# A change to a kernel

A Trainium2 kernel in raw Bass. Each change is traced through the code before it is run; then its result is given, and at the end why.

## The kernel

This version passes the check below. Parts that the changes do not touch are left out, as marked.

~~~python
import concourse.bass as bass
from concourse import mybir
from contextlib import ExitStack
def attention_layers(nc, x, ctx_nat, ctx_tr, self_mask, ctx_mask, front, dec, out):
    f32, i32 = mybir.dt.float32, mybir.dt.int32
    ALU, ACT, AX = mybir.AluOpType, mybir.ActivationFunctionType, mybir.AxisListType
    ds = bass.ds
    B, S, E = x.shape
    _, S2, C = ctx_nat.shape
    L, _, HDIM = dec["sa_q"].shape
    P = 128
    EK = E // P
    D = 64
    H = HDIM // D
    HC = HDIM // P
# ... lines 16 to 21 stand in the diff
    G = 4
    GB = H // G
    SG = NB * GB
    NH = NB * H
    V2 = HDIM // 512
# ... lines 27 to 35 stand in the diff
    FF_OUT = Q_END + FC // 2
    SA_LAG, CA_LAG = 3, 4
    SUM_LAG = 2
    PROBS, RAWS = 8, 3
    KEY_STEPS = {(1 if c < HC // 2 else NH - HC // 2) + c: c for c in range(HC)}
    EARLY = SA_LAG
    SUM_Q = SG + 2
    SUM_CA = SUM_Q + HC
    MAIN = {"proj0": FF_OUT - 1, "proj1": FF_OUT + 1, "score0": (SG + NH) // 2, "score1": (SG + NH) // 2,
# ... lines 45 to 47 left out
    BETWEEN = {"proj0": 1 + V2 + HC, "proj1": V2 + HC, "stats": 1, "tn": NB, "dve": 1 + 2 * EARLY, "pool": 1}
    FRONT_LOOP, START, MAIN_LOOP = range(3)
    class Place:
        def __init__(self, part, it=0):
            self.part, self.it, self.n = part, it, {}
        def base(self, name):
# ... lines 54 to 61 stand in the diff
            return self.base(name) + k + 1
        def next(self, name):
            self.n[name] = self.n.get(name, 0) + 1
            return self.n[name] - 1
        def check(self):
            want = (FRONT, BETWEEN, MAIN)[self.part]
            for name, n in self.n.items():
                assert n == want[name], (name, n, want[name])
    scope = ExitStack()
    with scope:
        def sb(name, shape, dt=f32):
            return scope.enter_context(nc.sbuf_tensor(name, shape, dt))
        def sem(name):
            return scope.enter_context(nc.semaphore(name))
        ident = sb("ident", [P, P])
        eps = sb("eps", [S, 2, NB])
        minus_half = sb("minus_half", [S, NB])
# ... lines 79 to 85 stand in the diff
        c_q = sb("c_q", [P, EK, HDIM])
        c_kT = sb("c_kT", [P, HC, C])
        c_v = sb("c_v", [P, H, 2, D])
        c_o = sb("c_o", [P, HC, E])
        f_1 = sb("f_1", [P, EK, FC * P])
        f_2 = sb("f_2", [P, FC, E])
        f_b1 = sb("f_b1", [P, FC])
        norm = sb("norm", [P, 2, EK])
        pre = sb("pre", [P, 2, EK])
        o_bias = sb("o_bias", [S, 3, E])
# ... lines 96 to 104 stand in the diff
        q_diag = k_diag
        v_all = sb("v", [P, NB * HDIM])
        v = v_all[0:S, :].rearrange("p (b n) -> p b n", b=NB)
        oT = sb("oT", [P, HC, T2])
# ... lines 109 to 112 left out
        raw = sb("raw", [S, RAWS, S2])
        prob = sb("prob", [KR, PROBS, G * S])
        probT = sb("probT", [KR, 2, KJ, G * S])
        negmax = sb("negmax", [P, G * SG + NH])
        total = sb("total", [P, G * SG + NH])
# ... lines 118 to 124 stand in the diff
        fw = [q_flat[:, 0:FW], q_flat[:, FW:2 * FW], oT[:, :, :].rearrange("p c t -> p (c t)")[:, 0:FW]]
        fwq = [a[:, 0:EK * E].rearrange("p (k n) -> p k n", k=EK) for a in fw]
# ... lines 127 to 136 stand in the diff
                 for n in ("proj0", "proj1", "score0", "score1", "tr0", "tr1", "sum0", "sum1")}
        ready = {n: sem(f"{n}_ready") for n in banks}
        taken = {n: sem(f"{n}_taken") for n in banks if "score" not in n}
        setup_ids = sem("setup_ids")
        setup_done = sem("setup_done")
        front_loaded = sem("front_loaded")
        x_loaded = sem("x_loaded")
        ctx_loaded = sem("ctx_loaded")
# ... lines 145 to 148 left out
        front_done = sem("front_done")
# ... lines 150 to 152 left out
        pool_step = sem("pool_step")
        passed = sem("passed")
        stats_ready = sem("stats_ready")
        rstd_ready = sem("rstd_ready")
        tn_ready = sem("tn_ready")
        resid_ready = sem("resid_ready")
        negmax_ready = sem("negmax_ready")
        exp_ready = sem("exp_ready")
        rtotal_ready = sem("rtotal_ready")
        prob_ready = sem("prob_ready")
        stored = sem("stored")
        SMALL = 6
        FRONT_DMAS = 3 * 6 + 2 + 1 + 5 + 2
        block = scope.enter_context(nc.Block())
        @block.sync
# ... lines 168 to 178 stand in the diff
            def load_pair_cmask(p):
                sp.dma_start(cmask[:, :, :], ctx_mask[ds(p * NB, NB)].partition_broadcast(P)).then_inc(cmask_loaded, 16)
            def chunks(a, l):
                return a[ds(l, 1)].rearrange("o (k p) n -> p (o k) n", p=P)
# ... lines 183 to 194 left out
            def load_ff(l):
                sp.dma_start(f_1[:, :, :], chunks(dec["ff_w1"], l)).then_inc(loaded["f_1"], 16)
                sp.dma_start(f_2[:, :, :], chunks(dec["ff_w2"], l)).then_inc(loaded["f_2"], 16)
            def load_small(l):
                sp.dma_start(f_b1[:, :], dec["ff_b1"][ds(l, 1)].rearrange("o p k -> p (o k)")).then_inc(loaded["small"], 16)
                for n, name in enumerate(("pre_g", "pre_b")):
                    sp.dma_start(pre[:, n, :], dec[name][ds(l, 1)].rearrange("o p k -> p (o k)"))\
# ... lines 202 to 208 stand in the diff
                for j, name in enumerate(("bq", "bk", "bv")):
# ... lines 210 to 216 stand in the diff
            for n, a in enumerate((front[0]["bo"], front[2]["bo"], front[1]["bv_row"], front[1]["gamma"], front[1]["beta"])):
                sp.dma_start(fbias[:, n, :], spread(a, KR)).then_inc(front_loaded, 16)
            for n, name in enumerate(("norm_g", "norm_b")):
                sp.dma_start(norm[:, n, :], dec[name]).then_inc(front_loaded, 16)
            load_qkv(0)
# ... lines 222 to 237 stand in the diff
                sp.wait_ge(cmask_used, at.it + 1)
                load_pair_cmask(p)
                sp.wait_ge(ready["proj1"], at.at("proj1", CA_OUT + 1))
                load_pair_ctx(p)
            def layer(l, last):
# ... lines 243 to 245 left out
                sp.wait_ge(ready["proj1"], at.at("proj1", Q_END))
                if last:
                    sp.wait_ge(smask_used, L * PAIRS)
# ... lines 249 to 268 left out
        def _(pool):
            pool.memset(ident[:, :], 0.0).then_inc(setup_ids, 1)
# ... lines 271 to 274 left out
            pool.memset(cbias[:, :, :], 0.0)
            pool.memset(c_v[:, :, :, :], 0.0)
            pool.memset(k_diag[:, :, :, :], 0.0).then_inc(setup_ids, 1)
            pool.wait_ge(setup_ids, 2)
            pool.affine_select(out=ident[:, :], in_=ident[:, :], compare_op=ALU.not_equal, fill=1.0, base=0,
# ... lines 280 to 302 stand in the diff
                pool.tensor_tensor(pr, pr, rtotal[0:S, G * g:G * g + G].unsqueeze(2).broadcast_to([S, G, S]), ALU.mult)\
                    .then_inc(prob_ready, 1)
            inverse_std(Place(START), 0)
            for g in range(EARLY - 1):
                normalise_group(Place(MAIN_LOOP), g)
            with pool.Fori(0, L) as l:
                with pool.Fori(0, PAIRS) as p:
                    at = Place(MAIN_LOOP, l * PAIRS + p)
                    pool.wait_ge(loaded["small"], (l + 1) * (16 * SMALL))
                    pool.wait_ge(taken["proj1"], at.emptied("proj1", 0))
                    pool.tensor_tensor(tw[:, :, :], t_all[:, ds(p * NB, NB), :],
                                       o_bias[:, 0, :].unsqueeze(1).broadcast_to([S, NB, E]), ALU.add).then_inc(resid_ready, 1)
# ... lines 315 to 331 left out
        def _(pe):
            def fill(at, name):
                if name in taken:
                    pe.wait_ge(taken[name], at.emptied(name, at.next(name)))
                return banks[name]
            def done(ins, name):
                ins.then_inc(ready[name], 1)
            def transposes_of(at, a, name="proj0"):
                bank = fill(at, name)
                for k in range(EK):
                    for b in range(NB):
                        ins = pe.transpose(bank[:, k * T2 + b * S:k * T2 + (b + 1) * S], a[:, b, k * P:(k + 1) * P],
                                           ident[0:S, 0:S])
                done(ins, name)
            def project(at, name, weights, moving):
                bank = fill(at, name)
                for k, (w, m) in enumerate(zip(weights, moving)):
                    ins = pe.matmul(bank[0:w.shape[1], 0:m.shape[1]], w, m, start=k == 0, stop=k == len(weights) - 1)
                done(ins, name)
            def out_rows(at, stationary, weights, written=False, slots=("proj1",), between=None):
                counts = dict(at.n)
                for b in range(NB):
                    if between and b == 1:
                        between()
                    if b < len(slots):
                        bank, col = fill(at, slots[b]), 0
                    else:
                        col = b * E
                    terms = [(a[:, b * S:(b + 1) * S], w) for a, w in zip(stationary, weights)]
                    for k, (a, w) in enumerate(terms):
                        if written and b == 0:
                            name, fills = f"proj{k % 2}", len(terms) // 2
                            pe.wait_ge(taken[name], at.emptied(name, counts[name] - fills + k // 2 + 1))
                        ins = pe.matmul(bank[0:S, col:col + E], a, w, start=k == 0, stop=k == len(terms) - 1)
                    if b >= NB - len(slots):
# ... lines 367 to 439 stand in the diff
                pe.wait_ge(tn_ready, at.at("tn", NB * (n + 1)))
                transposes_of(at, tn, name)
            def projected(at, name, w, m, c):
                project(at, name, [w[:, k, c * P:(c + 1) * P] for k in range(EK)], [m[:, k, :] for k in range(EK)])
# ... lines 444 to 446 left out
            def emptied(at, *names):
                for name in names:
                    pe.wait_ge(taken[name], at.emptied(name, at.n[name]))
# ... lines 450 to 587 left out
        def _(act):
            def filled(at, name):
                act.wait_ge(ready[name], at.at(name, at.next(name) + 1))
                return banks[name]
            def copy(o, i):
                return act.activation(o, i, ACT.Copy)
            def plus(o, i, bias):
                return act.activation(o, i, ACT.Identity, bias=bias)
            def softmax_row(at, k, o, i, scale, col):
                act.wait_ge(negmax_ready, at.at("negmax", k + 1))
                act.activation(o, i, ACT.Exp, bias=negmax[0:S, col:col + 1], scale=scale,
# ... lines 599 to 635 stand in the diff
                    ins = act.activation(o[:, k, :], bank[:, k * T2:(k + 1) * T2], ACT.Identity,
                                         scale=scale_bias[:, 0, k:k + 1], bias=scale_bias[:, 1, k:k + 1])
                ins.then_inc(taken[name], 1)
            def self_exponentials(at, t):
                act.wait_ge(ready[f"tr{t % 2}"], at.at(f"tr{t % 2}", t // 2 - PROBS // 2 + 1))
                act.wait_ge(negmax_ready, at.at("negmax", t + 1))
                bank = banks[f"score{t % 2}"]
                for h in range(G):
                    col = G * t + h
# ... lines 645 to 729 left out
        def _(dve):
            def filled(at, name):
                dve.wait_ge(ready[name], at.at(name, at.next(name) + 1))
                return banks[name]
            def gate(s, value):
                dve.wait_ge(s, value)
                dve.sem_inc(passed, 1)
            def link(at, ins):
                ins.then_inc(dve_step, 1)
                linked(at)
            def linked(at):
# ... lines 741 to 828 stand in the diff
                for b in range(NB):
                    normalise(tn[:, b, :], a, b).then_inc(tn_ready, 1)
            def diagonal(at, name, o, c):
                bank = filled(at, name)
# ... lines 833 to 835 left out
            def chunk(at, o, n):
                bank = filled(at, "proj1")
                dve.tensor_copy(o, bank[0:o.shape[0], 0:n]).then_inc(taken["proj1"], 1)
# ... lines 839 to 913 left out
                            dve.tensor_copy(probT[0:S, 1, 0, :], bank[0:S, 0:G * S]).then_inc(taken["tr1"], 1)
# ... lines 915 to 1012 left out
~~~

## The check

Each version is built for the chip and then run in the instruction-level simulator with its race detector on. The run must end, and the outputs must be finite and agree with the reference within bounds. A version can fail by a data race, a semaphore race, a deadlock, NaN or inf, wrong values, a read of memory that it has not written, or a refusal by the build. The simulator fills memory that was never written with NaN and refuses most reads of bytes that still belong to an earlier tile.

## Change 1, to the kernel above

~~~diff
--- before.py
+++ after.py
@@ -16,6 +16,7 @@
     FC = dec["ff_w1"].shape[2] // P
     NB = 2
     PAIRS = B // NB
+    assert B % (2 * NB) == 0
     T2 = NB * S
     KJ = 3
     KR = S2 // KJ
@@ -27,9 +28,11 @@
     FRONT_SCALE = float(E) ** -0.5
     SCALE = float(D) ** -0.5
     MASKED = -1.0e9 / SCALE
-    FRONT = {"proj0": 14, "proj1": 14, "score0": 3, "score1": 3, "tr0": 2, "tr1": 2, "sum0": 3, "sum1": 3,
-             "stats": 1, "tn": 1, "resid": 2, "negmax": 3 * NB, "exp": 3 * NB, "prob": 3 * NB, "rtotal": 0,
-             "dve": 4 * NB + 3, "pool": 1}
+    NU = 2
+    ROUNDS = PAIRS // NU
+    FRONT = {"proj0": 14 * NU, "proj1": 14 * NU, "score0": 3 * NU, "score1": 3 * NU, "tr0": 2 * NU, "tr1": 2 * NU,
+             "sum0": 3 * NU, "sum1": 3 * NU, "stats": NU, "tn": NU, "resid": 2 * NU, "negmax": 3 * NB * NU,
+             "exp": 3 * NB * NU, "prob": 3 * NB * NU, "rtotal": 0, "dve": (4 * NB + 3) * NU, "pool": NU}
     SA_OUT = 0
     CA_OUT = 1 + V2 + 3 * HC // 2
     Q_END = CA_OUT + 1 + HC // 2
@@ -54,8 +57,8 @@
             if self.part == FRONT_LOOP:
                 return self.it * FRONT[name]
             if self.part == START:
-                return PAIRS * FRONT[name]
-            return PAIRS * FRONT[name] + BETWEEN.get(name, 0) + self.it * MAIN[name]
+                return ROUNDS * FRONT[name]
+            return ROUNDS * FRONT[name] + BETWEEN.get(name, 0) + self.it * MAIN[name]
         def at(self, name, k):
             return self.base(name) + k
         def emptied(self, name, k):
@@ -79,7 +82,8 @@
         masked = sb("masked", [S, 1])
         t_all = sb("t_all", [S, B, E])
         ctxT = sb("ctxT", [P, B * S2])
-        ctxN = sb("ctxN", [KR, NB, KJ, C])
+        ctxN2 = sb("ctxN", [KR, NU, NB, KJ, C])
+        ctxN = ctxN2[:, 0]
         w_q = sb("w_q", [P, EK, HDIM])
         w_kv = sb("w_kv", [P, EK, 2 * HDIM])
         w_o = sb("w_o", [P, HC, E])
@@ -96,9 +100,11 @@
         tw = sb("tw", [S, NB, E])
         tn = sb("tn", [S, NB, E])
         stats = sb("stats", [S, NB, 6])
-        mv = sb("mv", [S, NB, 2])
-        veps = sb("veps", [S, NB])
-        rstd = sb("rstd", [S, NB])
+        mv2 = sb("mv", [S, NU, NB, 2])
+        mv = mv2[:, 0]
+        veps = sb("veps", [S, NU, NB])
+        rstd2 = sb("rstd", [S, NU, NB])
+        rstd = rstd2[:, 0]
         tnT = sb("tnT", [P, EK, T2])
         tnT_next = sb("tnT_next", [P, EK, T2])
         k_diag = sb("k_diag", [P, HC, 2, T2])
@@ -118,7 +124,8 @@
         rtotal = sb("rtotal", [P, G * SG + NH])
         smask = sb("smask", [S, NB, S], i32)
         smask0 = sb("smask0", [S, NB, S], i32)
-        cmask = sb("cmask", [P, NB, S2], i32)
+        cmask2 = sb("cmask", [P, NU, NB, S2], i32)
+        cmask = cmask2[:, 0]
         cbias = sb("cbias", [S, NB, S2])
         FW = 2 * EK * E + 2 * E
         q_flat = qcT[:, :, :].rearrange("p h t -> p (h t)")
@@ -127,10 +134,17 @@
         fwo = [a[:, EK * E:2 * EK * E].rearrange("p (k n) -> p k n", k=EK) for a in fw]
         fwk = [a[:, 2 * EK * E:2 * EK * E + E] for a in fw]
         fwv = [a[:, 2 * EK * E + E:FW] for a in fw]
-        fkT = v_all[:, 0:NB * EK * S2].rearrange("p (b k n) -> p b k n", b=NB, k=EK)
-        fqT = v_all[:, NB * EK * S2:NB * EK * S2 + EK * T2].rearrange("p (k n) -> p k n", k=EK)
-        fcT = sb("fcT", [P, T2])
-        faT = tnT_next
+        one = f_1[:, :, :].rearrange("p k n -> p (k n)")
+        two = f_2[:, :, :].rearrange("p k n -> p (k n)")
+        k_end, q_end = NB * EK * S2, NB * EK * S2 + EK * T2
+        fkT = [a[:, 0:k_end].rearrange("p (b k n) -> p b k n", b=NB, k=EK) for a in (v_all, two)]
+        fqT = [a.rearrange("p (k n) -> p k n", k=EK) for a in (v_all[:, k_end:q_end], one[:, 0:EK * T2])]
+        ftnT = [tnT, one[:, EK * T2:2 * EK * T2].rearrange("p (k n) -> p k n", k=EK)]
+        faT = [tnT_next, one[:, 2 * EK * T2:3 * EK * T2].rearrange("p (k n) -> p k n", k=EK)]
+        fcT = [sb("fcT", [P, T2]), one[:, 3 * EK * T2:3 * EK * T2 + T2]]
+        ftw = [tw, two[0:S, k_end:k_end + NB * E].rearrange("p (b e) -> p b e", b=NB)]
+        ftn = [tn, two[0:S, 0:NB * E].rearrange("p (b e) -> p b e", b=NB)]
+        fraw = [raw[:, 0], raw[:, 1], raw[:, 2], one[0:S, 3 * EK * T2 + T2:3 * EK * T2 + T2 + S2]]
         fcol = sb("fcol", [P, 3, 3, EK])
         fbias = prob[:, PROBS - 3:PROBS, :].rearrange("p a n -> p (a n)")[:, 0:5 * E].rearrange("p (a n) -> p a n", a=5)
         banks = {n: scope.enter_context(nc.psum_tensor(n, [P, 512], f32))
@@ -168,11 +182,11 @@
         def _(sp):
             def spread(a, rows):
                 return a.partition_broadcast(rows)
-            def load_pair_x(p):
-                sp.dma_start(tw[:, :, :], x[ds(p * NB, NB)].rearrange("b s e -> s b e")).then_inc(x_loaded, 16)
-                sp.dma_start(cmask[:, :, :], ctx_mask[ds(p * NB, NB)].partition_broadcast(P)).then_inc(x_loaded, 16)
-            def load_pair_ctx(p):
-                sp.dma_start(ctxN[:, :, :, :], ctx_nat[ds(p * NB, NB)].rearrange("b (j r) c -> r b j c", r=KR))\
+            def load_pair_x(p, u):
+                sp.dma_start(ftw[u][:, :, :], x[ds(p * NB, NB)].rearrange("b s e -> s b e")).then_inc(x_loaded, 16)
+                sp.dma_start(cmask2[:, u], ctx_mask[ds(p * NB, NB)].partition_broadcast(P)).then_inc(x_loaded, 16)
+            def load_pair_ctx(p, u=0):
+                sp.dma_start(ctxN2[:, u], ctx_nat[ds(p * NB, NB)].rearrange("b (j r) c -> r b j c", r=KR))\
                     .then_inc(ctx_loaded, 16)
             def load_pair_smask(p):
                 sp.dma_start(smask[:, :, :], self_mask[ds(p * NB, NB)].rearrange("b q k -> q b k")).then_inc(smask_loaded, 16)
@@ -202,7 +216,8 @@
                         .then_inc(loaded["small"], 16)
                 for n, name in enumerate(("sa_ob", "ca_ob", "ff_b2")):
                     sp.dma_start(o_bias[:, n, :], dec[name][ds(l, 1)].partition_broadcast(S)).then_inc(loaded["small"], 16)
-            load_pair_x(0)
+            for u in range(NU):
+                load_pair_x(u, u)
             for n in range(3):
                 sp.dma_start(fwq[n], front[n]["Wq"].rearrange("(k p) n -> p k n", p=P)).then_inc(front_loaded, 16)
                 sp.dma_start(fwk[n], front[n]["Wk"]).then_inc(front_loaded, 16)
@@ -210,7 +225,8 @@
                     sp.dma_start(fcol[:, n, j, :], front[n][name]).then_inc(front_loaded, 16)
                 if n == 0:
                     sp.dma_start(ctxT[:, :], ctx_tr).then_inc(front_loaded, 16)
-                    load_pair_ctx(0)
+                    for u in range(NU):
+                        load_pair_ctx(u, u)
                 sp.dma_start(fwv[n], front[n]["Wv"]).then_inc(front_loaded, 16)
                 if n != 1:
                     sp.dma_start(fwo[n], front[n]["Wo"].rearrange("(k p) n -> p k n", p=P)).then_inc(front_loaded, 16)
@@ -222,16 +238,17 @@
             load_w_o(0)
             sp.wait_ge(setup_done, 1)
             load_ca(0)
-            load_ff(0)
             load_small(0)
-            with sp.Fori(1, PAIRS) as p:
-                sp.wait_ge(front_done, p)
-                load_pair_x(p)
-                load_pair_ctx(p)
+            with sp.Fori(1, ROUNDS) as i:
+                for u in range(NU):
+                    sp.wait_ge(front_done, (i - 1) * NU + u + 1)
+                    load_pair_x(i * NU + u, u)
+                    load_pair_ctx(i * NU + u, u)
             sp.wait_ge(front_done, PAIRS)
             load_pair_ctx(0)
             load_pair_smask(0)
             load_pair_cmask(0)
+            load_ff(0)
             def next_pair(at, p):
                 sp.wait_ge(smask_used, at.it + 1)
                 load_pair_smask(p)
@@ -280,23 +297,26 @@
                                pattern=[[-1, P]], channel_multiplier=1).then_inc(setup_done, 1)
             for name in taken:
                 pool.sem_inc(taken[name], 1)
-            def inverse_std(at, which):
+            def inverse_std(at, which, u=0):
                 k = at.next("stats")
                 pool.wait_ge(stats_ready, at.at("stats", k + 1))
-                pool.tensor_tensor(veps[:, :], mv[:, :, 1], eps[:, which, :], ALU.add).then_inc(pool_step, 1)
+                pool.tensor_tensor(veps[:, u], mv2[:, u, :, 1], eps[:, which, :], ALU.add).then_inc(pool_step, 1)
                 pool.wait_ge(pool_step, at.at("pool", at.next("pool") + 1))
-                pool.tensor_tensor(rstd[:, :], veps[:, :], minus_half[:, :], ALU.pow).then_inc(rstd_ready, 1)
-            def add_bias(bias):
+                pool.tensor_tensor(rstd2[:, u], veps[:, u], minus_half[:, :], ALU.pow).then_inc(rstd_ready, 1)
+            def add_bias(bias, tw=tw):
                 pool.tensor_tensor(tw[:, :, :], tw[:, :, :], bias.unsqueeze(1).broadcast_to([S, NB, E]), ALU.add)\
                     .then_inc(resid_ready, 1)
             pool.wait_ge(front_loaded, 16 * FRONT_DMAS)
-            with pool.Fori(0, PAIRS) as p:
-                at = Place(FRONT_LOOP, p)
-                pool.wait_ge(ready["proj0"], at.at("proj0", 1))
-                add_bias(fbias[0:S, 0, :])
-                inverse_std(at, 1)
-                pool.wait_ge(ready["proj0"], at.at("proj0", 10))
-                add_bias(fbias[0:S, 1, :])
+            with pool.Fori(0, ROUNDS) as i:
+                at = Place(FRONT_LOOP, i)
+                for u in range(NU):
+                    pool.wait_ge(ready["proj0"], at.at("proj0", u + 1))
+                    add_bias(fbias[0:S, 0, :], ftw[u])
+                for u in range(NU):
+                    inverse_std(at, 1, u)
+                for u in range(NU):
+                    pool.wait_ge(ready["proj0"], at.at("proj0", 9 * NU + u + 1))
+                    add_bias(fbias[0:S, 1, :], ftw[u])
             def normalise_group(at, g):
                 pr = prob[0:S, g % PROBS, :].rearrange("p (h k) -> p h k", h=G)
                 pool.wait_ge(rtotal_ready, at.at("rtotal", g + 1))
@@ -367,73 +387,94 @@
                         done(ins, slots[b - NB + len(slots)])
             pe.wait_ge(setup_done, 1)
             pe.wait_ge(front_loaded, 16 * FRONT_DMAS)
-            with pe.Fori(0, PAIRS) as p:
-                at = Place(FRONT_LOOP, p)
-                pe.wait_ge(x_loaded, (p + 1) * 32)
-                pe.wait_ge(ctx_loaded, (p + 1) * 16)
+            with pe.Fori(0, ROUNDS) as i:
+                at = Place(FRONT_LOOP, i)
+                pe.wait_ge(x_loaded, (i + 1) * (32 * NU))
+                pe.wait_ge(ctx_loaded, (i + 1) * (16 * NU))
                 for n in range(3):
-                    if n == 1:
-                        pe.wait_ge(taken["proj1"], at.emptied("proj1", at.n["proj1"]))
-                    if n == 2:
-                        pe.wait_ge(tn_ready, p + 1)
-                    transposes_of(at, tw)
+                    before = at.n.get("proj1", 0)
+                    for u in range(NU):
+                        if n == 1:
+                            pe.wait_ge(taken["proj1"], at.emptied("proj1", before - NU + u + 1))
+                        if n == 2:
+                            pe.wait_ge(tn_ready, at.at("tn", u + 1))
+                        transposes_of(at, ftw[u])
                     pe.wait_ge(taken["proj0"], at.emptied("proj0", at.n["proj0"]))
-                    for e in range(EK):
-                        project(at, f"proj{e}", [fwq[n][:, k, e * P:(e + 1) * P] for k in range(EK)],
-                                [tnT[:, k, :] for k in range(EK)])
-                    for b in range(NB):
+                    start = {f"proj{e}": at.n.get(f"proj{e}", 0) for e in range(EK)}
+                    def front_query(u):
                         for e in range(EK):
-                            project(at, f"proj{e}", [fwk[n][:, e * P:(e + 1) * P]], [ctxT[:, ds(p * (NB * S2) + b * S2, S2)]])
-                    for b in range(NB):
-                        for e in range(EK):
-                            pe.wait_ge(taken[f"proj{e}"], at.emptied(f"proj{e}", at.n[f"proj{e}"] - (NB - 1 - b)))
-                        name = f"score{b}"
-                        if n == 1:
-                            pe.wait_ge(negmax_ready, at.at("negmax", b + 1))
-                        elif n == 2:
-                            pe.wait_ge(exp_ready, at.at("exp", NB + b + 1))
+                            project(at, f"proj{e}", [fwq[n][:, k, e * P:(e + 1) * P] for k in range(EK)],
+                                    [ftnT[u][:, k, :] for k in range(EK)])
+                    def front_keys(u):
+                        for b in range(NB):
+                            for e in range(EK):
+                                project(at, f"proj{e}", [fwk[n][:, e * P:(e + 1) * P]],
+                                        [ctxT[:, ds((i * NU + u) * (NB * S2) + b * S2, S2)]])
+                    def front_scores(u):
+                        for b in range(NB):
+                            for name in start:
+                                pe.wait_ge(taken[name], at.emptied(name, start[name] + (1 + NB) * u + 2 + b))
+                            name = f"score{b}"
+                            k = (n * NU + u) * NB + b
+                            if k >= NB:
+                                if (k - NB) // (NU * NB) == 1:
+                                    pe.wait_ge(exp_ready, at.at("exp", k - NB + 1))
+                                else:
+                                    pe.wait_ge(negmax_ready, at.at("negmax", k - NB + 1))
+                            if n != 1:
+                                project(at, name, [fqT[u][:, e, b * S:(b + 1) * S] for e in range(EK)],
+                                        [fkT[u][:, b, e, :] for e in range(EK)])
+                            else:
+                                bank = banks[name]
+                                for j in range(KJ):
+                                    for e in range(EK):
+                                        ins = pe.matmul(bank[0:KR, j * S:(j + 1) * S], fkT[u][:, b, e, j * KR:(j + 1) * KR],
+                                                        fqT[u][:, e, b * S:(b + 1) * S], start=e == 0, stop=e == EK - 1)
+                                done(ins, name)
+                    front_query(0)
+                    front_keys(0)
+                    front_query(1)
+                    front_scores(0)
+                    front_keys(1)
+                    front_scores(1)
+                    before = dict(at.n)
+                    if n != 1:
+                        for u in range(NU):
+                            for b in range(NB):
+                                name = f"tr{b}"
+                                pe.wait_ge(prob_ready, at.at("prob", (n * NU + u) * NB + b + 1))
+                                bank = fill(at, name)
+                                for j in range(KJ):
+                                    ins = pe.transpose(bank[0:KR, j * S:(j + 1) * S],
+                                                       prob[0:S, NB * u + b, j * KR:(j + 1) * KR], ident[0:S, 0:S])
+                                done(ins, name)
+                    for u in range(NU):
+                        for b in range(NB):
+                            if n != 1:
+                                pe.wait_ge(taken[f"tr{b}"], at.emptied(f"tr{b}", before.get(f"tr{b}", 0) + u + 1))
+                            else:
+                                pe.wait_ge(prob_ready, at.at("prob", (n * NU + u) * NB + b + 1))
+                            project(at, f"sum{b}", [ctxN2[:, u, b, j, :] for j in range(KJ)],
+                                    [probT[:, b, j, u * S:(u + 1) * S] for j in range(KJ)])
+                    for u in range(NU):
+                        for b in range(NB):
+                            pe.wait_ge(taken[f"sum{b}"], at.emptied(f"sum{b}", before.get(f"sum{b}", 0) + u + 1))
                         if n != 1:
-                            project(at, name, [fqT[:, e, b * S:(b + 1) * S] for e in range(EK)],
-                                    [fkT[:, b, e, :] for e in range(EK)])
+                            for e in range(EK):
+                                project(at, f"proj{e}", [fwv[n][:, e * P:(e + 1) * P]], [fcT[u][:, :]])
                         else:
-                            bank = banks[name]
-                            for j in range(KJ):
-                                for e in range(EK):
-                                    ins = pe.matmul(bank[0:KR, j * S:(j + 1) * S], fkT[:, b, e, j * KR:(j + 1) * KR],
-                                                    fqT[:, e, b * S:(b + 1) * S], start=e == 0, stop=e == EK - 1)
-                            done(ins, name)
+                            bank = fill(at, "proj1")
+                            for b in range(NB):
+                                o = bank[0:S, b * E:(b + 1) * E]
+                                pe.matmul(o, fcT[u][:, b * S:(b + 1) * S], fwv[n], start=True, stop=False)
+                                for j in range(KJ):
+                                    ins = pe.matmul(o, probT[:, b, j, u * S:(u + 1) * S], fbias[0:KR, 2, :], start=False,
+                                                    stop=j == KJ - 1)
+                            done(ins, "proj1")
                     if n != 1:
-                        for b in range(NB):
-                            name = f"tr{b}"
-                            pe.wait_ge(prob_ready, at.at("prob", NB * n + b + 1))
-                            bank = fill(at, name)
-                            for j in range(KJ):
-                                ins = pe.transpose(bank[0:KR, j * S:(j + 1) * S], prob[0:S, b, j * KR:(j + 1) * KR],
-                                                   ident[0:S, 0:S])
-                            done(ins, name)
-                    for b in range(NB):
-                        if n != 1:
-                            pe.wait_ge(taken[f"tr{b}"], at.emptied(f"tr{b}", at.n[f"tr{b}"]))
-                        else:
-                            pe.wait_ge(prob_ready, at.at("prob", NB * n + b + 1))
-                        project(at, f"sum{b}", [ctxN[:, b, j, :] for j in range(KJ)],
-                                [probT[:, b, j, 0:S] for j in range(KJ)])
-                    for b in range(NB):
-                        pe.wait_ge(taken[f"sum{b}"], at.emptied(f"sum{b}", at.n[f"sum{b}"]))
-                    if n != 1:
-                        for e in range(EK):
-                            project(at, f"proj{e}", [fwv[n][:, e * P:(e + 1) * P]], [fcT[:, :]])
-                        for e in range(EK):
-                            pe.wait_ge(taken[f"proj{e}"], at.emptied(f"proj{e}", at.n[f"proj{e}"]))
-                        out_rows(at, [faT[:, e, :] for e in range(EK)], [fwo[n][:, e, :] for e in range(EK)])
-                    else:
-                        bank = fill(at, "proj1")
-                        for b in range(NB):
-                            o = bank[0:S, b * E:(b + 1) * E]
-                            pe.matmul(o, fcT[:, b * S:(b + 1) * S], fwv[n], start=True, stop=False)
-                            for j in range(KJ):
-                                ins = pe.matmul(o, probT[:, b, j, 0:S], fbias[0:KR, 2, :], start=False, stop=j == KJ - 1)
-                        done(ins, "proj1")
+                        for u in range(NU):
+                            pe.wait_ge(taken["proj0"], at.emptied("proj0", before["proj0"] + u + 1))
+                            out_rows(at, [faT[u][:, e, :] for e in range(EK)], [fwo[n][:, e, :] for e in range(EK)])
                 at.check()
             pe.wait_ge(front_done, PAIRS)
             def normed(at, n, name):
@@ -599,37 +640,52 @@
                                accum_out=total[0:S, col:col + 1]).then_inc(exp_ready, 1)
             act.wait_ge(setup_done, 1)
             act.wait_ge(front_loaded, 16 * FRONT_DMAS)
-            with act.Fori(0, PAIRS) as p:
-                at = Place(FRONT_LOOP, p)
+            with act.Fori(0, ROUNDS) as i:
+                at = Place(FRONT_LOOP, i)
                 for n in range(3):
-                    bank = filled(at, "proj0")
-                    copy(tnT[:, :, :].rearrange("p k t -> p (k t)"), bank[:, 0:EK * T2]).then_inc(taken["proj0"], 1)
-                    bank = filled(at, "proj0")
-                    plus(fqT[:, 0, :], bank[:, 0:T2], fcol[:, n, 0, 0:1]).then_inc(taken["proj0"], 1)
-                    for b in range(NB):
+                    def front_query(u):
                         bank = filled(at, "proj0")
-                        plus(fkT[:, b, 0, :], bank[:, 0:S2], fcol[:, n, 1, 0:1]).then_inc(taken["proj0"], 1)
-                    for b in range(NB):
-                        if n != 1:
-                            softmax_row(at, NB * n + b, prob[0:S, b, 0:S2], raw[:, b, :], -1.0, b)
-                        else:
-                            bank = banks[f"score{b}"]
-                            act.wait_ge(negmax_ready, at.at("negmax", NB * n + b + 1))
-                            for j in range(KJ):
-                                ins = act.activation(prob[0:KR, b, j * S:(j + 1) * S], bank[0:KR, j * S:(j + 1) * S],
-                                                     ACT.Exp, bias=negmax[0:KR, NB + KJ * b + j:NB + KJ * b + j + 1],
-                                                     scale=FRONT_SCALE,
-                                                     accum_out=total[0:KR, NB + KJ * b + j:NB + KJ * b + j + 1])
-                            ins.then_inc(exp_ready, 1)
+                        plus(fqT[u][:, 0, :], bank[:, 0:T2], fcol[:, n, 0, 0:1]).then_inc(taken["proj0"], 1)
+                    def front_keys(u):
+                        for b in range(NB):
+                            bank = filled(at, "proj0")
+                            plus(fkT[u][:, b, 0, :], bank[:, 0:S2], fcol[:, n, 1, 0:1]).then_inc(taken["proj0"], 1)
+                    def front_softmax(u):
+                        for b in range(NB):
+                            m, k = NB * u + b, (n * NU + u) * NB + b
+                            if n != 1:
+                                softmax_row(at, k, prob[0:S, m, 0:S2], fraw[m], -1.0, m)
+                            else:
+                                bank = banks[f"score{b}"]
+                                act.wait_ge(negmax_ready, at.at("negmax", k + 1))
+                                for j in range(KJ):
+                                    col = NU * NB + KJ * m + j
+                                    ins = act.activation(prob[0:KR, m, j * S:(j + 1) * S], bank[0:KR, j * S:(j + 1) * S],
+                                                         ACT.Exp, bias=negmax[0:KR, col:col + 1], scale=FRONT_SCALE,
+                                                         accum_out=total[0:KR, col:col + 1])
+                                ins.then_inc(exp_ready, 1)
+                    for u in range(NU):
+                        bank = filled(at, "proj0")
+                        copy(ftnT[u].rearrange("p k t -> p (k t)") if u else ftnT[u][:, :, :].rearrange("p k t -> p (k t)"),
+                             bank[:, 0:EK * T2]).then_inc(taken["proj0"], 1)
+                    front_query(0)
+                    front_keys(0)
+                    front_query(1)
+                    front_softmax(0)
+                    front_keys(1)
+                    front_softmax(1)
                     if n != 1:
-                        bank = filled(at, "tr0")
-                        copy(probT[:, 0, :, 0:S], bank[0:KR, 0:KJ * S].rearrange("p (j s) -> p j s", j=KJ))\
-                            .then_inc(taken["tr0"], 1)
-                    bank = filled(at, "sum0")
-                    copy(fcT[:, 0:S], bank[:, 0:S]).then_inc(taken["sum0"], 1)
+                        for u in range(NU):
+                            bank = filled(at, "tr0")
+                            copy(probT[:, 0, :, u * S:(u + 1) * S], bank[0:KR, 0:KJ * S].rearrange("p (j s) -> p j s", j=KJ))\
+                                .then_inc(taken["tr0"], 1)
+                    for u in range(NU):
+                        bank = filled(at, "sum0")
+                        copy(fcT[u][:, 0:S], bank[:, 0:S]).then_inc(taken["sum0"], 1)
                     if n != 1:
-                        bank = filled(at, "proj0")
-                        plus(faT[:, 0, :], bank[:, 0:T2], fcol[:, n, 2, 0:1]).then_inc(taken["proj0"], 1)
+                        for u in range(NU):
+                            bank = filled(at, "proj0")
+                            plus(faT[u][:, 0, :], bank[:, 0:T2], fcol[:, n, 2, 0:1]).then_inc(taken["proj0"], 1)
             def normed(at, o, scale_bias, name):
                 bank = filled(at, name)
                 for k in range(EK):
@@ -741,88 +797,109 @@
                 gate(dve_step, at.at("dve", at.next("dve") + 1))
             def plus(o, i, bias):
                 return dve.tensor_scalar(o, i, bias, None, ALU.add)
-            def statistics(at, a):
+            def statistics(at, a, u=0):
                 for b in range(NB):
                     ins = dve.bn_stats(stats[:, b, :], a[:, b, :])
-                variances(at, ins)
-            def variances(at, ins):
+                variances(at, ins, u)
+            def variances(at, ins, u=0):
                 link(at, ins)
                 for b in range(NB):
-                    ins = dve.bn_aggr(mv[:, b, :], stats[:, b, :])
+                    ins = dve.bn_aggr(mv2[:, u, b, :], stats[:, b, :])
                 ins.then_inc(stats_ready, 1)
             def wait_rstd(at):
                 dve.wait_ge(rstd_ready, at.at("stats", at.next("stats") + 1))
-            def normalise(o, a, b):
-                return dve.tensor_scalar(o, a[:, b, :], mv[:, b, 0:1], rstd[:, b:b + 1], ALU.subtract, ALU.mult)
+            def normalise(o, a, b, u=0):
+                return dve.tensor_scalar(o, a[:, b, :], mv2[:, u, b, 0:1], rstd2[:, u, b:b + 1], ALU.subtract, ALU.mult)
             dve.wait_ge(setup_done, 1)
             dve.wait_ge(front_loaded, 16 * FRONT_DMAS)
-            with dve.Fori(0, PAIRS) as p:
-                at = Place(FRONT_LOOP, p)
-                dve.wait_ge(x_loaded, (p + 1) * 32)
+            with dve.Fori(0, ROUNDS) as i:
+                at = Place(FRONT_LOOP, i)
+                dve.wait_ge(x_loaded, (i + 1) * (32 * NU))
                 for n in range(3):
-                    bank = filled(at, "proj1")
-                    plus(fqT[:, 1, :], bank[:, 0:T2], fcol[:, n, 0, 1:2]).then_inc(taken["proj1"], 1)
-                    for b in range(NB):
+                    def front_query(u):
                         bank = filled(at, "proj1")
-                        plus(fkT[:, b, 1, :], bank[:, 0:S2], fcol[:, n, 1, 1:2]).then_inc(taken["proj1"], 1)
-                    for b in range(NB):
+                        plus(fqT[u][:, 1, :], bank[:, 0:T2], fcol[:, n, 0, 1:2]).then_inc(taken["proj1"], 1)
+                    def front_keys(u):
+                        for b in range(NB):
+                            bank = filled(at, "proj1")
+                            plus(fkT[u][:, b, 1, :], bank[:, 0:S2], fcol[:, n, 1, 1:2]).then_inc(taken["proj1"], 1)
+                    def columns_of(m):
+                        return slice(NU * NB + KJ * m, NU * NB + KJ * (m + 1))
+                    def front_maxima(u):
+                        for b in range(NB):
+                            m = NB * u + b
+                            if n != 1:
+                                k = at.next(f"score{b}")
+                                gate(ready[f"score{b}"], at.at(f"score{b}", k + 1))
+                                dve.tensor_tensor_reduce(out=fraw[m], in0=banks[f"score{b}"][0:S, 0:S2], in1=cbias[:, b, :],
+                                                         scale=-FRONT_SCALE, scalar=3.4e38, op0=ALU.add, op1=ALU.min,
+                                                         accum_out=negmax[0:S, m:m + 1]).then_inc(negmax_ready, 1)
+                            else:
+                                bank = filled(at, f"score{b}")
+                                link(at, dve.reduce_max(rtotal[0:KR, columns_of(m)],
+                                                        bank[0:KR, 0:KJ * S].rearrange("p (j s) -> p j s", j=KJ), AX.X))
+                                dve.tensor_scalar(negmax[0:KR, columns_of(m)], rtotal[0:KR, columns_of(m)], -FRONT_SCALE,
+                                                  None, ALU.mult).then_inc(negmax_ready, 1)
+                    def front_probabilities(u):
+                        for b in range(NB):
+                            m = NB * u + b
+                            dve.wait_ge(exp_ready, at.at("exp", (n * NU + u) * NB + b + 1))
+                            if n != 1:
+                                link(at, dve.reciprocal(rtotal[0:S, m:m + 1], total[0:S, m:m + 1]))
+                                dve.tensor_scalar(prob[0:S, m, 0:S2], prob[0:S, m, 0:S2], rtotal[0:S, m:m + 1], None,
+                                                  ALU.mult).then_inc(prob_ready, 1)
+                            else:
+                                link(at, dve.reciprocal(rtotal[0:KR, columns_of(m)], total[0:KR, columns_of(m)]))
+                                dve.tensor_tensor(probT[:, b, :, u * S:(u + 1) * S],
+                                                  prob[0:KR, m, 0:KJ * S].rearrange("p (j s) -> p j s", j=KJ),
+                                                  rtotal[0:KR, columns_of(m)].unsqueeze(2).broadcast_to([KR, KJ, S]), ALU.mult)\
+                                    .then_inc(prob_ready, 1)
+                    front_query(0)
+                    front_keys(0)
+                    front_query(1)
+                    front_maxima(0)
+                    front_keys(1)
+                    front_probabilities(0)
+                    front_maxima(1)
+                    front_probabilities(1)
+                    if n != 1:
+                        for u in range(NU):
+                            bank = filled(at, "tr1")
+                            dve.tensor_copy(probT[:, 1, :, u * S:(u + 1) * S],
+                                            bank[0:KR, 0:KJ * S].rearrange("p (j s) -> p j s", j=KJ)).then_inc(taken["tr1"], 1)
+                    for u in range(NU):
+                        bank = filled(at, "sum1")
+                        dve.tensor_copy(fcT[u][:, S:T2], bank[:, 0:S]).then_inc(taken["sum1"], 1)
+                    if n != 1:
+                        for u in range(NU):
+                            bank = filled(at, "proj1")
+                            plus(faT[u][:, 1, :], bank[:, 0:T2], fcol[:, n, 2, 1:2]).then_inc(taken["proj1"], 1)
+                    for u in range(NU):
                         if n != 1:
-                            k = at.next(f"score{b}")
-                            gate(ready[f"score{b}"], at.at(f"score{b}", k + 1))
-                            dve.tensor_tensor_reduce(out=raw[:, b, :], in0=banks[f"score{b}"][0:S, 0:S2], in1=cbias[:, b, :],
-                                                     scale=-FRONT_SCALE, scalar=3.4e38, op0=ALU.add, op1=ALU.min,
-                                                     accum_out=negmax[0:S, b:b + 1]).then_inc(negmax_ready, 1)
-                        else:
-                            bank = filled(at, f"score{b}")
-                            cols = slice(NB + KJ * b, NB + KJ * (b + 1))
-                            link(at, dve.reduce_max(rtotal[0:KR, cols],
-                                                    bank[0:KR, 0:KJ * S].rearrange("p (j s) -> p j s", j=KJ), AX.X))
-                            dve.tensor_scalar(negmax[0:KR, cols], rtotal[0:KR, cols], -FRONT_SCALE, None, ALU.mult)\
-                                .then_inc(negmax_ready, 1)
-                    for b in range(NB):
-                        k = NB * n + b
-                        if n != 1:
-                            dve.wait_ge(exp_ready, at.at("exp", k + 1))
-                            link(at, dve.reciprocal(rtotal[0:S, b:b + 1], total[0:S, b:b + 1]))
-                            dve.tensor_scalar(prob[0:S, b, 0:S2], prob[0:S, b, 0:S2], rtotal[0:S, b:b + 1], None, ALU.mult)\
-                                .then_inc(prob_ready, 1)
-                        else:
-                            cols = slice(NB + KJ * b, NB + KJ * (b + 1))
-                            dve.wait_ge(exp_ready, at.at("exp", k + 1))
-                            link(at, dve.reciprocal(rtotal[0:KR, cols], total[0:KR, cols]))
-                            dve.tensor_tensor(probT[:, b, :, 0:S], prob[:, b, 0:KJ * S].rearrange("p (j s) -> p j s", j=KJ),
-                                              rtotal[0:KR, cols].unsqueeze(2).broadcast_to([KR, KJ, S]), ALU.mult)\
-                                .then_inc(prob_ready, 1)
-                    if n != 1:
-                        bank = filled(at, "tr1")
-                        dve.tensor_copy(probT[:, 1, :, 0:S], bank[0:KR, 0:KJ * S].rearrange("p (j s) -> p j s", j=KJ))\
-                            .then_inc(taken["tr1"], 1)
-                    bank = filled(at, "sum1")
-                    dve.tensor_copy(fcT[:, S:T2], bank[:, 0:S]).then_inc(taken["sum1"], 1)
-                    if n != 1:
+                            dve.wait_ge(resid_ready, at.at("resid", at.next("resid") + 1))
                         bank = filled(at, "proj1")
-                        plus(faT[:, 1, :], bank[:, 0:T2], fcol[:, n, 2, 1:2]).then_inc(taken["proj1"], 1)
-                        dve.wait_ge(resid_ready, at.at("resid", at.next("resid") + 1))
-                    bank = filled(at, "proj1")
-                    dve.tensor_tensor(tw[:, :, :], bank[0:S, 0:NB * E].rearrange("p (b e) -> p b e", b=NB), tw[:, :, :],
-                                      ALU.add).then_inc(taken["proj1"], 1)
+                        dve.tensor_tensor(ftw[u][:, :, :], bank[0:S, 0:NB * E].rearrange("p (b e) -> p b e", b=NB),
+                                          ftw[u][:, :, :], ALU.add).then_inc(taken["proj1"], 1)
+                        if n == 1:
+                            dve.wait_ge(taken["proj1"], at.emptied("proj1", at.n["proj1"]))
+                            statistics(at, ftw[u], u)
                     if n == 1:
-                        dve.wait_ge(taken["proj1"], at.emptied("proj1", at.n["proj1"]))
-                        statistics(at, tw)
-                        wait_rstd(at)
-                        for b in range(NB):
-                            ins = normalise(tn[:, b, :], tw, b)
-                        link(at, ins)
-                        link(at, dve.tensor_tensor(tn[:, :, :], tn[:, :, :],
-                                                   fbias[0:S, 3, :].unsqueeze(1).broadcast_to([S, NB, E]), ALU.mult))
-                        dve.tensor_tensor(tw[:, :, :], tn[:, :, :],
-                                          fbias[0:S, 4, :].unsqueeze(1).broadcast_to([S, NB, E]), ALU.add)\
-                            .then_inc(tn_ready, 1)
-                dve.wait_ge(taken["proj1"], at.emptied("proj1", at.n["proj1"]))
-                dve.tensor_copy(t_all[:, ds(p * NB, NB), :], tw[:, :, :])
-                pair_ctx = ctxT[:, ds(p * (NB * S2), NB * S2)]
-                dve.scalar_tensor_tensor(pair_ctx, cmask[:, :, :].rearrange("p b s -> p (b s)"), 0.0, pair_ctx,
-                                         ALU.not_equal, ALU.mult).then_inc(front_done, 1)
+                        for u in range(NU):
+                            wait_rstd(at)
+                            for b in range(NB):
+                                ins = normalise(ftn[u][:, b, :], ftw[u], b, u)
+                            link(at, ins)
+                            link(at, dve.tensor_tensor(ftn[u][:, :, :], ftn[u][:, :, :],
+                                                       fbias[0:S, 3, :].unsqueeze(1).broadcast_to([S, NB, E]), ALU.mult))
+                            dve.tensor_tensor(ftw[u][:, :, :], ftn[u][:, :, :],
+                                              fbias[0:S, 4, :].unsqueeze(1).broadcast_to([S, NB, E]), ALU.add)\
+                                .then_inc(tn_ready, 1)
+                for u in range(NU):
+                    dve.wait_ge(taken["proj1"], at.emptied("proj1", at.n["proj1"] - NU + u + 1))
+                    dve.tensor_copy(t_all[:, ds((i * NU + u) * NB, NB), :], ftw[u][:, :, :])
+                    pair_ctx = ctxT[:, ds((i * NU + u) * (NB * S2), NB * S2)]
+                    dve.scalar_tensor_tensor(pair_ctx, cmask2[:, u].rearrange("p b s -> p (b s)"), 0.0, pair_ctx,
+                                             ALU.not_equal, ALU.mult).then_inc(front_done, 1)
             dve.wait_ge(front_done, PAIRS)
             def normed(at, a):
                 wait_rstd(at)
~~~

### Trace

1. Hunks in order.
- An assert on B, then NU = 2 and ROUNDS = PAIRS // 2. FRONT counts are doubled, and `base` uses ROUNDS * FRONT.
- ctxN, mv, veps, rstd and cmask gain a u dimension, with the old names as views of u = 0.
- Second copies of fkT, fqT, ftnT, faT, fcT, ftw and ftn, and the last entry of fraw, are carved from f_1 (`one`) and f_2 (`two`).
- SP loads two pairs per round, and `load_ff(0)` moves behind `front_done >= PAIRS`.
- Pool gets u loops for bias and rstd.
- PE, ACT and DVE front loops are rewritten with both pairs interleaved, on the same banks proj0/1, score0/1, tr0/1 and sum0/1.

2. Counts for one round.
- PE proj0: per n, 2 transposes plus 2·(1+2) = 8, so 24; plus 2 `fwv` fills for each of n = 0 and 2, giving 28 = 14·NU.
- PE proj1: 6 per n = 18, plus 4 fwv fills and 6 output fills = 28.
- score, sum: 6 each; tr: 4.
- DVE links per pair: 2·NB in n = 0 and 2, 2·NB in n = 1, plus 3, giving 4·NB + 3.
- Pool: resid 4, stats 2, pool 2.
All agree with FRONT. ROUNDS * FRONT equals the old PAIRS * FRONT, so main-loop bases do not move.

3. Can the Pool waits name the wrong fill? `at.at("proj0", u + 1)` is the n = 0 transpose of pair u. The second wait is `9 * NU + u + 1`: n = 0 uses 8 + 2 = 10, n = 1 uses 8, so 18 fills precede n = 2 and fills 19 and 20 are its transposes. Pool therefore edits `ftw[u]` only after PE has read it. DVE waits for `resid_ready` before adding. This closes.

4. Projection banks. PE fills q0, k00, k01, q1, then scores(0), then k10, k11, scores(1). `start + 3*u + 2 + b` asks 2, 3, 5, 6 emptied: q0 and k00; k01; through k10; through k11. Each score matmul sees its keys. ACT and DVE consume in the same order, q0, k0, q1, softmax or maxima, k1.

5. Does the interleave deadlock? PE's k11 on proj0 needs ACT to take k10, which follows softmax(0), which needs DVE maxima(0), which needs scores(0), already issued. DVE's keys(1) then needs k11, and its probabilities(0) needs exp, which ACT did earlier. In n = 1, scores(1) waits for exp of pair 0, also earlier on ACT. No cycle.

6. Score bank reuse. For k = 2 (n = 0, u = 1) PE waits negmax ≥ 1. The DVE reduce that reads the bank carries that increment. For k = 6 and 7, (k−2)//4 = 1, so it waits exp ≥ 5 and 6; ACT reads the bank last there, after DVE's maximum. k = 8 and 9 (n = 2, u = 0) wait exp 7 and 8. k = 4 and 5 wait negmax 3 and 4. No PSUM collision is found in these refills: PE is held by these waits.

7. tr, sum and output. `before` is snapshotted ahead of the transposes, so tr waits ask before + u + 1. `sum` waits do likewise. `out_rows` waits proj0 `before + u + 1`, meaning faT[u][:, 0], and its proj1 fill waits for all earlier proj1 takes, covering faT[u][:, 1]. In n = 1 `fill(at, "proj1")` holds pair 1 until DVE has added pair 0. The two groups within the bank are sequential: b = 0 finishes before b = 1's start clears bits, so the Trainium skill's PSUM warning about two open groups does not bite.

8. The shared `stats` tile: could pair 1's `bn_stats` overwrite what pair 0's `bn_aggr` reads? Between them stands pair 1's add, whose `taken["proj1"]` increment DVE itself waits for. VectorE's queue is strict FIFO in the Trainium skill's PSUM page, so the earlier aggregate precedes that add. mv2, veps and rstd2 are separate by u. This holds.

9. Overlap by design: `ftn[1]` is `two[0:S, 0:NB*E]`, inside `fkT[1]`. DVE writes ftn[1] in n = 1 after proj1 fills that follow PE's scores(1). The next fkT[1] write, n = 2 keys(1), follows PE's transpose of ftw[1], which waits `tn_ready` for u = 1, after DVE's last ftn[1] read. Ordered both ways. `ftw[1]` starts at k_end = 4·S2.

10. Sizes. Only two proj banks with EK = 2 give E = 256. fbias in three prob slots needs 12·S ≥ 1280, so S ≥ 107. `prob[0:S]` in a KR-row tile gives S ≤ KR, so S2 is 321 to 384 and k_end ≥ 1284 > 512; ftn and ftw do not overlap. `one` needs 14·S + S2 columns, which is at most 2048 when S = KR = 120, but 2176 when S = KR = 128. Its width is 256·FC. FC is not printed, so the fit of `fraw[3]` cannot be formed. Frequent `0:S` slices of 128-row tiles point to S below 128. Growth is about 6 KiB per partition; the total cannot be formed.

11. Loads. `x_loaded >= (i+1)*64` is every DMA issued through round i, and `ctx_loaded` at 32 per round likewise, so no partial sum can satisfy them. A reload of u = 0 after `front_done` touches ftw[0], cmask2[:,0] and ctxN2[:,0], whose last readers are that DVE instruction itself or precede it or its PE output. After `front_done >= PAIRS` every user of `one` and `two` is finished: the last faT[1] read feeds the proj1 fill that DVE took.

12. prob and probT reuse. prob slots 0 to 3 stay clear of fbias in slots 5 to 7. ACT's n = 1 exp overwrites prob[m] only after scores that PE issued after its n = 0 transposes. DVE's n = 1 probT writes follow PE's n = 0 sums by the same chain. negmax columns reach 4 + 12 = 16, inside G·SG + NH.

13. Weighing: no fault is found in the printed lines. The riskiest new access is ftn[1] inside fkT[1], closed by `pe.wait_ge(tn_ready, at.at("tn", u + 1))`. The remaining doubt is the unprinted width of f_1 and the space total. The forecast is a pass.

Verdict before the run: it passes the check (chance of passing: 76 in 100).

### Result

The version passed the check.

## Why change 1 passed

A near version failed with a data race:

~~~text
RaceCondition: Single-core race (core 0)
WRITE(tn) without proper synchronization with prior op READ(tn) which is DVE instruction #68, but this WRITE is only synchronized with DVE instructions through #67.
Prior Instruction I-3273 : DVE TensorTensor out=[dt.float32@tw_set:[[512, 112], [1, 512]]] in=[dt.float32@tn_set:[[512, 112], [1, 512]], dt.float32@prob_set+3264:[[3584, 112], [0, 2], [1, 256]]] op=AluOpType.add  update:S[tn_ready]++1
[cut]
~~~

From that version to this one:

~~~diff
--- before.py
+++ after.py
@@ -144,4 +144,5 @@
         fcT = [sb("fcT", [P, T2]), one[:, 3 * EK * T2:3 * EK * T2 + T2]]
         ftw = [tw, two[0:S, k_end:k_end + NB * E].rearrange("p (b e) -> p b e", b=NB)]
+        ftn = [tn, two[0:S, 0:NB * E].rearrange("p (b e) -> p b e", b=NB)]
         fraw = [raw[:, 0], raw[:, 1], raw[:, 2], one[0:S, 3 * EK * T2 + T2:3 * EK * T2 + T2 + S2]]
         fcol = sb("fcol", [P, 3, 3, EK])
@@ -887,9 +888,9 @@
                             wait_rstd(at)
                             for b in range(NB):
-                                ins = normalise(tn[:, b, :], ftw[u], b, u)
+                                ins = normalise(ftn[u][:, b, :], ftw[u], b, u)
                             link(at, ins)
-                            link(at, dve.tensor_tensor(tn[:, :, :], tn[:, :, :],
+                            link(at, dve.tensor_tensor(ftn[u][:, :, :], ftn[u][:, :, :],
                                                        fbias[0:S, 3, :].unsqueeze(1).broadcast_to([S, NB, E]), ALU.mult))
-                            dve.tensor_tensor(ftw[u][:, :, :], tn[:, :, :],
+                            dve.tensor_tensor(ftw[u][:, :, :], ftn[u][:, :, :],
                                               fbias[0:S, 4, :].unsqueeze(1).broadcast_to([S, NB, E]), ALU.add)\
                                 .then_inc(tn_ready, 1)
~~~

The most fragile place is the `for u in range(NU)` normalising loop in n = 1. Pair 0's last `dve.tensor_tensor` reads the normalised tile and only does `.then_inc(tn_ready, 1)`; no `link` follows. Pair 1's `normalise` comes next, after `wait_rstd(at)`. That wait depends on the second `stats_ready`, which DVE raised before this loop, so it says nothing about the add.

In the near version both pairs used `tn`. The message shows this: the unordered prior read is I-3273, the add from `tn_set` into `tw_set`, DVE instruction #68, and the write is covered only through #67. #67 is likely the linked multiply.

This version writes pair 1 into `ftn[u][:, b, :]`, with `two[0:S, 0:NB * E]` for u = 1, so no write to `tn` follows that read within the round. In the next round, the n = 1 wait on `taken["proj1"]` before `statistics` covers the old add.

The borrowed bytes lie in `fkT[1]`. The projection fills order PE's score reads before them, and `pe.wait_ge(tn_ready, at.at("tn", u + 1))` holds the n = 2 key writes behind them.

That this same-engine write after a read on DVE needs synchronization comes from the message. The Trainium skill's VectorE page measures only read-after-write, so harm on a chip is not run.

The trace in hindsight. The forecast was right. Step 9 decided it by ordering `ftn[1]` inside `fkT[1]` both ways. It took the second tile as given, though: no step asked whether pair 1's `normalise` could overwrite what pair 0's unlinked add reads, the hazard the near version met. Step 8 put that question only to `stats`.

Step 1 is false in one item: "mv, veps, rstd and cmask gain a u dimension, with the old names as views of u = 0". `veps` has no such view; it is itself `[S, NU, NB]`.

Step 10 left the width of f_1 and the space total open; the pass settles both for the tested shapes. The message prints 112 partitions, so S = 112 and `one` needs 1568 + S2 columns.

To carry over. When a loop is unrolled over two work items that share a scratch tile on one engine, check that a wait covers the first item's last read before the second item's first write, or that each has its own tile; then check who else uses the borrowed bytes.
